# Residual add moved from the vector engine to accumulating DMAs, with a pixel-ordered output tile and beta map

A Trainium2 kernel in raw Bass, reviewed for correctness before it was run.

## The reference

~~~python
import numpy as np
import jax
import jax.numpy as jnp
def _softmax(x, axis=-1):
    return jax.nn.softmax(x, axis=axis)
def _gelu(x):
    return jax.nn.gelu(x, approximate=True)
def _silu(x):
    return jax.nn.silu(x)
def _sigmoid(x):
    return jax.nn.sigmoid(x)
def _layernorm(x, axis=-1, eps=1e-5):
    m = jnp.mean(x, axis=axis, keepdims=True)
    v = jnp.var(x, axis=axis, keepdims=True)
    return (x - m) / jnp.sqrt(v + eps)
def _scatter_add(tgt, idx, src, axis=0):
    return tgt.at[idx].add(src)
def _segment_sum(src, seg, n):
    return jax.ops.segment_sum(src, seg, n)
kernel_name = 'mk_conv_preact_d1_conv_nchw256_3b7cc1'
def setup_inputs(seed: int = 0):
    np.random.seed(seed)
    _w = jnp.asarray
    def _rec_inputs():
        import jax
        import jax.numpy as jnp
        _gk = jax.random.key(seed)
        x = -0.0003957 + 1 * jax.random.normal(jax.random.fold_in(_gk, 1), (16, 256, 56, 56), jnp.float32)
        return x
    x = _rec_inputs()
    def _L0_conv_setup():
        import jax, jax.numpy as jnp
        import numpy as np
        from jax import lax
        EPS = 0.0001
        K, STRIDE, PAD = (3, 1, 1)
        def _conv_nchw(x, w, stride, pad):
            return lax.conv_general_dilated(x, w, window_strides=(stride, stride), padding=[(pad, pad), (pad, pad)], dimension_numbers=('NCHW', 'OIHW', 'NCHW'))
        key = jax.random.key(seed)
        ks = jax.random.split(key, 6)
        N, C, H, W = (16, 256, 56, 56)
        Cout = 256
        return {'x': jax.random.normal(ks[0], (N, C, H, W), jnp.float32), 'bn_gamma': jax.random.uniform(ks[1], (C,), jnp.float32, 0.5, 1.5), 'bn_beta': jax.random.normal(ks[2], (C,), jnp.float32) * 0.1, 'conv_w': jax.random.normal(ks[3], (Cout, C, K, K), jnp.float32) * (1.0 / np.sqrt(C * K * K)), 'conv_b': jax.random.normal(ks[4], (Cout,), jnp.float32) * 0.01, 'beta_conv_b': jax.random.normal(ks[5], (1,), jnp.float32) * 0.01}
    _L0_conv_all = _L0_conv_setup()
    _L0_conv_in = {k: v for k, v in _L0_conv_all.items() if k in ('bn_gamma', 'bn_beta', 'conv_w', 'conv_b', 'beta_conv_b', )}
    del _L0_conv_all
    return {
        "x": x,
        "L0_conv_bn_gamma": _L0_conv_in["bn_gamma"],
        "L0_conv_bn_beta": _L0_conv_in["bn_beta"],
        "L0_conv_conv_w": _L0_conv_in["conv_w"],
        "L0_conv_conv_b": _L0_conv_in["conv_b"],
        "L0_conv_beta_conv_b": _L0_conv_in["beta_conv_b"],
    }
def reference(x, L0_conv_bn_gamma, L0_conv_bn_beta, L0_conv_conv_w, L0_conv_conv_b, L0_conv_beta_conv_b):
    import jax
    import jax.numpy as jnp
    def _L0_conv_ref(x, bn_gamma, bn_beta, conv_w, conv_b, beta_conv_b):
        import jax, jax.numpy as jnp
        import numpy as np
        from jax import lax
        EPS = 0.0001
        K, STRIDE, PAD = (3, 1, 1)
        def _conv_nchw(x, w, stride, pad):
            return lax.conv_general_dilated(x, w, window_strides=(stride, stride), padding=[(pad, pad), (pad, pad)], dimension_numbers=('NCHW', 'OIHW', 'NCHW'))
        mean = jnp.mean(x, axis=(0, 2, 3), keepdims=True)
        var = jnp.mean(jnp.square(x - mean), axis=(0, 2, 3), keepdims=True)
        xn = (x - mean) * lax.rsqrt(var + EPS)
        xn = xn * bn_gamma[None, :, None, None] + bn_beta[None, :, None, None]
        t = jnp.where(xn >= 0.0, 1.0, 0.0)
        t = jnp.where(xn <= 0.0, -1.0, t).astype(xn.dtype)
        xc = jnp.clip(xn, -1.0, 1.0)
        c_sum = jnp.sum(xc * t, axis=1, keepdims=True)
        c_cnt = jnp.sum(jnp.abs(t), axis=1, keepdims=True)
        y = _conv_nchw(t, conv_w, STRIDE, PAD) + conv_b[None, :, None, None]
        ones_k = jnp.ones((1, 1, K, K), x.dtype)
        b_sum = _conv_nchw(c_sum, ones_k, STRIDE, PAD) + beta_conv_b[0]
        b_cnt = _conv_nchw(c_cnt, ones_k, STRIDE, PAD) + beta_conv_b[0]
        beta_map = b_sum / b_cnt
        return y * beta_map
    def _gn(v, G=32, eps=1e-5):
        B_, C_, H_, W_ = v.shape
        g = v.reshape(B_, G, C_ // G, H_, W_)
        m = jnp.mean(g, axis=(2, 3, 4), keepdims=True)
        s = jnp.var(g, axis=(2, 3, 4), keepdims=True)
        return ((g - m) / jnp.sqrt(s + eps)).reshape(v.shape)
    def _ln_c(v, eps=1e-6):
        m = jnp.mean(v, axis=1, keepdims=True)
        s = jnp.var(v, axis=1, keepdims=True)
        return (v - m) / jnp.sqrt(s + eps)
    def _ln_t(v, eps=1e-5):
        m = jnp.mean(v, axis=-1, keepdims=True)
        s = jnp.var(v, axis=-1, keepdims=True)
        return (v - m) / jnp.sqrt(s + eps)
    def _to_tokens(v):
        B_, C_, H_, W_ = v.shape
        return v.reshape(B_, C_, H_ * W_).transpose(0, 2, 1)
    def _from_tokens(t, like):
        B_, C_, H_, W_ = like.shape
        return t.transpose(0, 2, 1).reshape(B_, C_, H_, W_)
    x = x + _L0_conv_ref(_gn(x), L0_conv_bn_gamma, L0_conv_bn_beta, L0_conv_conv_w, L0_conv_conv_b, L0_conv_beta_conv_b)
    return x
_drawn_inputs = setup_inputs
def setup_inputs(seed=0):
    import zlib
    import numpy as np
    out = dict(_drawn_inputs(seed))
    spreads = {}
    factors = {'L0_conv_conv_b': 8.0}
    for name, (base, spread) in spreads.items():
        noise = np.random.default_rng([zlib.crc32(name.encode()), seed]).standard_normal(out[name].shape)
        drawn = base * np.exp(spread * noise) if base else spread * noise
        out[name] = jnp.asarray(drawn.astype(out[name].dtype))
    for name, factor in factors.items():
        out[name] = (out[name] * factor).astype(out[name].dtype)
    return out
~~~

## The kernel before

This version passed the check below.

Parts that the change does not touch are left out, as marked.

~~~python
from contextlib import ExitStack
import concourse.bass as bass
from concourse import mybir
F32 = mybir.dt.float32
F16 = mybir.dt.float16
U32 = mybir.dt.uint32
ALU = mybir.AluOpType
ACT = mybir.ActivationFunctionType
AX = mybir.AxisListType
P = 128
NI, C, H, W = 16, 256, 56, 56
CT = C // P
HR = H // 2
HPX = HR * W
J = W // 4
N = HR * J
NX = N + J
K6 = 6
G4 = 2 * CT
UP = 60
GROUP = 8
GN_EPS, BN_EPS = 1e-5, 1e-4
SROWS = 7
SN = SROWS * W
SCH = HPX // SN
VPLANE = {0: 0, 5: 1, 1: 2, 2: 3, 3: 4, 4: 5}
BANKS = (1, 3, 2, 4, 0, 5)
C_GROUP, C_SEL, C_TRI, C_COUNT = 0, P, P + 15, P + 15 + P
C_FOLD = C_COUNT + W
C_WIDTH = C_FOLD + 32
SQ = 32
NB = HPX // SQ
LAST_PARTS = ((G4 * NI - 1, 0, N // 2), (G4 * NI, N // 2, N))
def conv_preact(nc, x, w_t, gamma, beta, conv_b, beta_b, consts, sum_rows, map_rows, out):
# ... lines 35 to 38 left out
    with ExitStack() as ctx:
        def sb(name, shape, dt=F32):
            return ctx.enter_context(nc.sbuf_tensor(name, shape, dt))
        def sem(name):
            return ctx.enter_context(nc.semaphore(name))
        xb = sb("xb", [P, 2, CT, 2, HPX])
        U = sb("U", [P, CT, 2, K6, 3, C], F16)
        V = sb("V", [P, 2, CT, K6, (H + 2) * J], F16)
        u = sb("u", [P, 2, HR + 1, UP], F16)
        T = sb("T", [P, K6, NX], F16)
        T4 = sb("T4", [P, 4, NX], F16)
        cq = sb("cq", [P, 4, NX], F16)
        aq = sb("aq", [P, 2, NX], F16)
        r = sb("r", [P, CT, HPX + W])
        ssum = sb("ssum", [P, HPX])
        parts = sb("parts", [P, 2, HPX], F16)
        turned = parts[:, :, :].rearrange("p a f -> p (a f)").bitcast(F32)
        quarter = sb("quarter", [P, 2, NB])
        sel = sb("sel", [P, 15], F16)
        bmap = sb("bmap", [P, 2, HPX])
        m13 = sb("m13", [P, 2, N])
        sd = sb("sd", [P, 4, N])
        y = sb("y", [P, 2, 4, N])
        cs8 = sb("cs8", [2 * SCH, SN])
        cs49 = sb("cs49", [NB, 2, SQ])
        crow = sb("crow", [H, W + 2])
        hsum = sb("hsum", [H, 2, W])
        bm = sb("bm", [H, 4, J])
        rcount = sb("rcount", [H, W])
        cst = sb("cst", [P, C_WIDTH])
        vec = sb("vec", [P, 3, CT])
        bb = sb("bb", [P, 1])
        one = sb("one", [1, 1])
        inv_s = sb("inv_s", [P, CT])
        neg_inv = sb("neg_inv", [P, CT])
        st = sb("st", [P, 2, CT, 8, 6])
        mark = sb("mark", [P, 2, CT])
        mvt = sb("mvt", [P, 2, CT, 2])
        mv = sb("mv", [P, NI, CT, 2])
        AB = sb("AB", [P, NI, 2, CT])
        eps = sb("eps", [P, 2])
        ab = sb("ab", [P, 2, 2, CT])
        spare = y[:, :, :, :].rearrange("p a i n -> p (a i n)")
        tmp = spare[:, 0:8 * NI * CT].rearrange("p (k s) -> p k s", k=8)
        bnv = spare[:, 8 * NI * CT:8 * (NI + 1) * CT].rearrange("p (k c) -> p k c", k=8)
        scratch = V[:, :, :, :, :].rearrange("p a c k n -> p (a c k n)").bitcast(F32)
        wt = scratch[:, 0:CT * 9 * C].rearrange("p (c a b o) -> p c a b o", c=CT, a=3, b=3)
        wtmp = scratch[:, CT * 9 * C:CT * 9 * C + 6 * 3 * C].rearrange("p (k a o) -> p k a o", k=6, a=3)
        mxb, scl = (scratch[:, (CT * 9 + 18 + k) * C:(CT * 9 + 18 + k + 1) * C] for k in range(2))
        acc = ctx.enter_context(nc.psum_tensor("acc", [P, K6, 512], F32))
        csum = ctx.enter_context(nc.psum_tensor("csum", [P, 512], F32))
        box = ctx.enter_context(nc.psum_tensor("box", [P, 512], F32))
        w_in = [sem(f"w_in{c}") for c in range(CT)]
        vec_in, cst_in = sem("vec_in"), sem("cst_in")
        x_in = [[sem(f"x_in{a}{g}") for g in range(G4)] for a in range(2)]
        x_out = [[sem(f"x_out{a}{g}") for g in range(G4)] for a in range(2)]
        stats_read, aggr_done, mv_done = sem("stats_read"), sem("aggr_done"), sem("mv_done")
        wmax, wall, wrow, wscale = sem("wmax"), sem("wall"), sem("wrow"), sem("wscale")
        w_pool, w_act, scale_ready = sem("w_pool"), sem("w_act"), sem("scale_ready")
        step, dev_ready, grp = sem("step"), sem("dev_ready"), sem("grp")
        var_ready, root_out, coef_ready = (
            sem(s) for s in ("var_ready", "root_out", "coef_ready"))
        pads, weights_ready = sem("pads"), sem("weights_ready")
        ab_ready, u_ready, u1_ready, t_ready, cq_done, aq_done, v_ready = (
            sem(s) for s in ("ab_ready", "u_ready", "u1_ready", "t_ready", "cq_done", "aq_done", "v_ready"))
        hi_ready, lo_ready = sem("hi_ready"), sem("lo_ready")
        turned_done, quarter_ready = sem("turned_done"), sem("quarter_ready")
        xn_ready, clip, abs_done, q_ready, s_ready, cs_done, cs8_ready, cs_stored, crow_in = (
            sem(s) for s in ("xn_ready", "clip", "abs_done", "q_ready", "s_ready", "cs_done", "cs8_ready",
                             "cs_stored", "crow_in"))
        hpart, hsum_ready, box_done, bm_ready, bm_stored = (
            sem(s) for s in ("hpart", "hsum_ready", "box_done", "bm_ready", "bm_stored"))
        bmap_in = [sem(f"bmap_in{h}") for h in range(2)]
        m13_done, m24_done, m05_done, ev13, sd_done, y05_done, y_done, scaled, added = (
            sem(s) for s in ("m13_done", "m24_done", "m05_done", "ev13", "sd_done", "y05_done",
                             "y_done", "scaled", "added"))
        WA = 12
        WP = 15
        STAT_LOADS = 16 * (NI // 2)
        def arrived(n, parity):
            return STAT_LOADS + 8 * (n - parity)
        def at_least(eng, s, value):
            if not (isinstance(value, int) and value <= 0):
                eng.wait_ge(s, value)
        def chunk(a, g):
            return xb[:, a, g % 2, g // 2, :]
        def x_and_y(a, g, lo, hi):
            return (chunk(a, g)[:, 4 * lo:4 * hi].rearrange("p (r j i) -> p r j i", j=J, i=4),
                    y[:, g % 2, :, lo:hi].rearrange("p i (r j) -> p r j i", j=J))
        def rows_of(m, g):
            halo = isinstance(m, int) and m == 0
            return (HR * (g // 2) + halo * (g // 2), HR + (-halo if g // 2 else halo))
        def turned_until(m, h):
            return 2 * m + h - 1
        block = ctx.enter_context(nc.Block())
        @block.sync
        def _(sp):
            def stat_loads(i, even):
                for o, a in enumerate((1, 0)):
                    for g in range(G4):
                        if not isinstance(i, int):
                            sp.wait_ge(stats_read, 8 * i - 8 + G4 * o + g + 1)
                        sp.dma_start(chunk(a, g), x_v[even + a, g % 2, g // 2])\
                          .then_inc(x_in[a][g], 16)
            for c in range(CT):
                sp.dma_start(wt[:, c], w_v[:, c].rearrange("p (a b o) -> p a b o", a=3, b=3)).then_inc(w_in[c], 16)
            stat_loads(0, NI - 2)
            with sp.Fori(1, NI // 2) as i:
                stat_loads(i, i * -2 + (NI - 2))
            def crow_load(m):
                sp.wait_ge(cs8_ready, m + 1)
                if isinstance(m, int) and m == 0:
                    sp.dma_start(sum_rows[m].rearrange("(k f) -> k f", f=SN), cs8[:, :]).then_inc(cs_stored, 16)
                else:
                    sp.dma_start(sum_rows[m].rearrange("(h k f) -> k h f", h=2, f=SQ), cs49[:, :, :])\
                      .then_inc(cs_stored, 16)
                sp.wait_ge(cs_stored, 16 * m + 16)
                at_least(sp, hsum_ready, m)
                sp.dma_start(crow[:, 1:W + 1], sum_rows[m].rearrange("(r w) -> r w", w=W)).then_inc(crow_in, 16)
            def store(n, a, g):
                sp.wait_ge(added, 4 * n + g + 1)
                sp.dma_start(out_v[n, g % 2, g // 2], chunk(a, g)).then_inc(x_out[a][g], 16)
            def load(n, a, g, pair, ahead):
                src = x_v[n] if pair is None else x_pairs[pair + ahead // 2, ahead % 2]
                sp.wait_ge(x_out[a][g], 8 * (n - a))
                sp.dma_start(chunk(a, g), src[g % 2, g // 2]).then_inc(x_in[a][g], 16)
            def image(n, a, loads, last_loads, prep, first=False, pair=None):
                sp.wait_ge(bm_ready, n + 1)
                sp.dma_start(map_rows[n].rearrange("(h i r j) -> h r i j", h=2, i=4, r=HR)[0],
                             bm[0:HR]).then_inc(bm_stored, 16)
                sp.dma_start(map_rows[n].rearrange("(h i r j) -> h r i j", h=2, i=4, r=HR)[1],
                             bm[HR:H]).then_inc(bm_stored, 16)
                sp.wait_ge(bm_stored, 32 * n + 32)
                for h in range(2):
                    if not first:
                        sp.wait_ge(scaled, 4 * n - 2 + 2 * h)
                    sp.dma_start(bmap[:, h, :],
                                 map_rows[bass.ds(n, 1), h * HPX:(h + 1) * HPX].to_broadcast([P, HPX]))\
                      .then_inc(bmap_in[h], 16)
                if not first:
                    store(n - 1, 1 - a, 3)
                    if last_loads:
                        load(n + 1, 1 - a, 3, pair, 2 - a)
                for g in range(3):
                    if prep and g == 2:
                        crow_load(n + 1)
                    store(n, a, g)
                    if loads:
                        load(n + 2, a, g, pair, 3 - a)
            crow_load(0)
            image(0, 0, loads=True, last_loads=False, prep=True, first=True)
            with sp.Fori(0, (NI - 4) // 2) as i:
                image(2 * i + 1, 1, loads=True, last_loads=True, prep=True, pair=i)
                image(2 * i + 2, 0, loads=True, last_loads=True, prep=True, pair=i)
            image(NI - 3, 1, loads=True, last_loads=True, prep=True)
            image(NI - 2, 0, loads=False, last_loads=True, prep=True)
            image(NI - 1, 1, loads=False, last_loads=False, prep=False)
            for s, lo, hi in LAST_PARTS:
                sp.wait_ge(added, s + 1)
                sp.dma_start(out_v[NI - 1, 1, 1][:, 4 * lo:4 * hi], chunk(1, 3)[:, 4 * lo:4 * hi])\
                  .then_inc(x_out[1][3], 16)
            for a in range(2):
                for g in range(G4):
                    sp.wait_ge(x_out[a][g], 16 * (NI // 2 + (a == 1 and g == 3)))
        @block.gpsimd
        def _(pool):
            done = [0]
            def after_own():
                pool.wait_ge(w_pool, done[0])
            def signal(ins):
                ins.then_inc(w_pool, 1)
                done[0] += 1
            pool.wait_ge(wmax, 1)
            nc.gpsimd.partition_all_reduce(mxb[:, :], scl[:, :], P, bass.bass_isa.ReduceOp.max)\
              .then_inc(wall, 1)
            pool.wait_ge(wscale, 1)
            for ci in range(CT):
                w0, w1, w2 = (wt[:, ci, :, d, :] for d in range(3))
                E, PP, Q, G0, G2, HH = (wtmp[:, k] for k in range(6))
                for dy in range(3):
                    signal(nc.gpsimd.tensor_tensor(
                        wt[:, ci, dy], wt[:, ci, dy], scl[:, None, :].to_broadcast([P, 3, C]), ALU.mult))
                if ci:
                    pool.wait_ge(w_act, WA * ci)
                after_own()
                signal(nc.gpsimd.tensor_tensor(E, w0, w2, ALU.add))
                after_own()
                signal(nc.gpsimd.tensor_tensor(PP, E, w1, ALU.add))
                signal(nc.gpsimd.tensor_tensor(Q, E, w1, ALU.subtract))
                pool.wait_ge(w_act, WA * ci + 3)
                signal(nc.gpsimd.tensor_tensor(G0, G0, G2, ALU.add))
                after_own()
                signal(nc.gpsimd.tensor_tensor(G2, G0, HH, ALU.add))
                signal(nc.gpsimd.tensor_tensor(HH, G0, HH, ALU.subtract))
                for o, (k, src) in enumerate(((0, w0), (5, w2), (1, PP), (2, Q), (3, G2), (4, HH))):
                    pool.wait_ge(w_act, WA * ci + 6 + o + 1)
                    signal(nc.gpsimd.tensor_tensor(U[:, ci, 1, k], src, U[:, ci, 0, k], ALU.subtract))
            after_own()
            pool.wait_ge(scale_ready, 1)
            for a in range(2):
                for ci in range(CT):
                    for e in (0, (H + 1) * J):
                        last = nc.gpsimd.memset(V[:, a, ci, :, e:e + J], 0.0)
                        last.then_inc(weights_ready, 1)
            def sum_rest(m, h):
                pool.wait_ge(hi_ready, 2 * m + h + 1)
                at_least(pool, cs_done, 2 * m + h)
                nc.gpsimd.tensor_tensor(parts[:, 1], ssum[:, :], parts[:, 0], ALU.subtract).then_inc(lo_ready, 1)
            sum_rest(0, 0)
            sum_rest(0, 1)
        @block.scalar
        def _(act):
            act.dma_start(cst[:, :], consts).then_inc(cst_in, 16)
            for k, v in enumerate((gamma, beta, conv_b)):
                act.dma_start(vec[:, k, :], v).then_inc(vec_in, 16)
            act.dma_start(bb[:, :], beta_b.to_broadcast([P, 1])).then_inc(vec_in, 16)
            for ci in range(CT):
                w0, w1, w2 = (wt[:, ci, :, d, :] for d in range(3))
                E, PP, Q, G0, G2, HH = (wtmp[:, k] for k in range(6))
                base = WP * ci
                act.wait_ge(w_pool, base + 3)
                nc.scalar.activation(G0, w0, ACT.Copy, scale=1 / 24).then_inc(w_act, 1)
                nc.scalar.activation(G2, w2, ACT.Copy, scale=1 / 6).then_inc(w_act, 1)
# ... lines 262 to 277 left out
            def coefficients(m, a):
                src = AB[:, m:m + 1] if isinstance(m, int) else AB[:, bass.ds(m, 1)]
                nc.scalar.activation(ab[:, a:a + 1], src, ACT.Copy).then_inc(ab_ready, 1)
                act.wait_ge(ab_ready, m + 1)
            def signs(m, a, g):
# ... lines 283 to 285 left out
                act.wait_ge(x_in[a][g], arrived(m, a))
                if rows > HR:
                    act.wait_ge(x_in[a][g + 2], arrived(m, a))
                by_vector = isinstance(m, int) and s == 1
                if not by_vector:
                    at_least(act, t_ready, 3 * s)
                    nc.scalar.activation(
                        u[:, 0, 0:rows, 1:W + 1],
                        xb[:, a, c, :, :].rearrange("p h (r w) -> p (h r) w", w=W)[:, row:row + rows],
                        ACT.Sign, scale=ab[:, a, 0, c:c + 1], bias=ab[:, a, 1, c:c + 1]).then_inc(u_ready, 1)
                at_least(act, cq_done, s)
                at_least(act, aq_done, s)
                if by_vector:
                    act.wait_ge(u1_ready, 1)
                else:
                    act.wait_ge(u_ready, 1 if isinstance(m, int) and s == 0 else s)
                col = lambda first, step, count: u[:, int(by_vector), 0:rows, first:first + 4 * J].rearrange(
                    "p r (j q) -> p q r j", q=4)[:, 0:(count - 1) * step + 1:step]
                view = lambda t: t[:, :, 0:rows * J].rearrange("p q (r j) -> p q r j", j=J)
# ... lines 305 to 307 left out
            def absolute(m, a, g):
                c, h = g % 2, g // 2
                act.wait_ge(x_in[a][g], arrived(m, a))
                at_least(act, s_ready, 2 * m + h)
                nc.scalar.activation(r[:, c, 0:HPX], chunk(a, g), ACT.Abs, scale=ab[:, a, 0, c:c + 1],
                                     bias=ab[:, a, 1, c:c + 1]).then_inc(abs_done, 1)
                if c == 1:
# ... lines 315 to 317 left out
            def sum_high(m, h):
                act.wait_ge(s_ready, 2 * m + h + 1)
                at_least(act, cs_done, 2 * m + h)
                nc.scalar.activation(parts[:, 0], ssum[:, :], ACT.Copy).then_inc(hi_ready, 1)
            def channel_sums(m):
                act.wait_ge(cs_done, 2 * m + 2)
                at_least(act, cs_stored, 16 * m)
                if isinstance(m, int) and m == 0:
                    to, of = cs8[:, :], csum[0:2 * SCH, 0:SN]
                else:
                    to, of = cs49[:, :, :].rearrange("p h f -> p (h f)"), csum[0:NB, 0:2 * SQ]
                nc.scalar.activation(to, of, ACT.Copy, bias=float(P)).then_inc(cs8_ready, 1)
            def evacuate(n, g, part=None):
                s, lo, hi = part or (4 * n + g, 0, N)
                act.wait_ge(m13_done, s + 1)
                at_least(act, sd_done, 2 * s)
                scale = inv_s[:, g % 2:g % 2 + 1]
                nc.scalar.activation(m13[:, 0, lo:hi], acc[:, 0, lo:hi], ACT.Identity, scale=scale,
                                     bias=vec[:, 2, g % 2:g % 2 + 1]).then_inc(ev13, 1)
                nc.scalar.activation(m13[:, 1, lo:hi], acc[:, 1, lo:hi], ACT.Copy, scale=scale).then_inc(ev13, 1)
            act.wait_ge(coef_ready, 1)
            act.wait_ge(pads, 5)
# ... lines 340 to 378 left out
        def _(pe):
# ... lines 380 to 411 left out
            def boxed(n):
                pe.wait_ge(hsum_ready, n + 1)
                at_least(pe, bm_ready, n)
                nc.tensor.matmul(box[:, 0:W], cst[0:H, C_TRI:C_TRI + P], hsum[:, 1, :],
                                 start=True, stop=True).then_inc(box_done, 1)
            def products(n, a, g, pair, part=None):
                h, co = g // 2, g % 2
                s, lo, hi = part or (4 * n + g, 0, N)
                free, count = ((ev13, 2), (sd_done, 2), (y05_done, 1))[pair]
                at_least(pe, free, count * s)
                for b in (2 * pair, 2 * pair + 1):
                    k = BANKS[b]
                    for ci in range(CT):
                        for dy in range(3):
                            at = (HR * h + dy) * J
                            for digits in range(2):
                                last = nc.tensor.matmul(
# ... lines 429 to 431 left out
                                    stop=(ci == CT - 1 and dy == 2 and digits == 1))
                last.then_inc((m13_done, m24_done, m05_done)[pair], 1)
            def image(n, a):
                pe.wait_ge(v_ready, 4 * n + 4)
# ... lines 436 to 474 left out
        def _(dve):
# ... lines 476 to 490 left out
            def statistics(i, last=False):
                for o, a in enumerate((1, 0)):
# ... lines 493 to 498 left out
                    for c in range(CT):
                        dve.wait_ge(stats_read, 8 * i + G4 * o + 3 + c)
                        nc.vector.memset(mark[:, a, c:c + 1], 0.0)
                        nc.vector.bn_aggr(mv[:, a, c, :] if last else mvt[:, a, c, :], st[:, a, c])\
# ... lines 503 to 512 left out
            chain(nc.vector.tensor_scalar(scl[:, :], scl[:, :], 2.0 ** 14, None, ALU.mult))
            nc.vector.tensor_scalar(mxb[:, :], mxb[:, :], 2.0 ** -14, None, ALU.mult).then_inc(wrow, 1)
            nc.vector.memset(crow[:, 0:1], 0.0).then_inc(wscale, 1)
            dve.wait_ge(scale_ready, 1)
            chain(nc.vector.tensor_copy(inv_s[:, :], box[:, 0:CT]))
            nc.vector.tensor_scalar(neg_inv[:, :], inv_s[:, :], -1.0, None, ALU.mult).then_inc(scale_ready, 1)
            dve.wait_ge(cst_in, 16)
            dve.wait_ge(vec_in, 64)
# ... lines 521 to 545 left out
            chain(nc.vector.tensor_tensor(d, mean, csum[:, 0:NI * CT], ALU.subtract))
            nc.vector.tensor_tensor(d2, d, d, ALU.mult).then_inc(dev_ready, 1)
            nc.vector.tensor_copy(mg, csum[:, 0:NI * CT])
            dve.wait_ge(root_out, 1)
# ... lines 550 to 557 left out
            chain(nc.vector.tensor_tensor(gm, gm, gm, ALU.mult))
            chain(nc.vector.tensor_tensor(gm, gm, av, ALU.add))
            nc.vector.tensor_reduce(vs, by_c(gm), AX.X, ALU.add).then_inc(var_ready, 1)
            dve.wait_ge(var_ready, 1)
            nc.vector.tensor_scalar(bv, vs, 1.0 / NI, BN_EPS, ALU.mult, ALU.add)
            dve.wait_ge(root_out, 2)
            inverse_root(bv, rs, bt, vec[:, 0, :])
            nc.vector.scalar_tensor_tensor(out=off, in0=mu, scalar=-1.0 / NI, in1=rs,
                                           op0=ALU.mult, op1=ALU.mult)
            of_ab = lambda k: AB[:, :, k, :].rearrange("p n c -> p c n")
            chain(nc.vector.tensor_tensor(of_ab(0), by_c(a_), all_n(rs), ALU.mult))
            nc.vector.tensor_tensor(off, off, vec[:, 1, :], ALU.add)
            chain(nc.vector.tensor_tensor(of_ab(1), of_ab(0), by_c(mg), ALU.mult))
            nc.vector.tensor_tensor(of_ab(1), all_n(off), of_ab(1), ALU.subtract).then_inc(coef_ready, 1)
            def transform(m, a, g):
# ... lines 573 to 575 left out
                vk = lambda k, count=1: V[:, a, c, VPLANE[k]:VPLANE[k] + count, at:at + n]
                if not (isinstance(m, int) and m == 0):
                    dve.wait_ge(m05_done, 4 * m - 4)
                at_least(dve, v_ready, s)
                dve.wait_ge(t_ready, 3 * s + 2)
                nc.vector.tensor_tensor(cq[:, :, 0:n], T[:, 0:4, 0:n], T4[:, :, 0:n], ALU.subtract)\
# ... lines 582 to 587 left out
                nc.vector.scalar_tensor_tensor(out=vk(1), in0=cq[:, 2:3, 0:n], scalar=6.0, in1=cq[:, 1:2, 0:n],
                                               op0=ALU.add, op1=ALU.add)
                nc.vector.tensor_tensor(vk(2), cq[:, 2:3, 0:n], cq[:, 1:2, 0:n], ALU.subtract)
                dve.wait_ge(aq_done, s + 1)
                nc.vector.tensor_tensor(vk(3), aq[:, 0:1, 0:n], aq[:, 1:2, 0:n], ALU.add)
                nc.vector.tensor_tensor(vk(4), aq[:, 0:1, 0:n], aq[:, 1:2, 0:n], ALU.subtract)\
                  .then_inc(v_ready, 1)
            def normalized(h):
                at_least(dve, s_ready, h)
                for c in (1, 0):
                    with_signs = h == 0 and c == 1
                    count = HPX + (W if with_signs else 0)
                    for part in (h, 1) if with_signs else (h,):
                        dve.wait_ge(x_in[0][2 * part + c], arrived(0, 0))
                    nc.vector.tensor_scalar(
                        r[:, c, 0:count], xb[:, 0, c, :, :].rearrange("p h f -> p (h f)")[:, h * HPX:h * HPX + count],
                        AB[:, 0, 0, c:c + 1], AB[:, 0, 1, c:c + 1], ALU.mult, ALU.add).then_inc(xn_ready, 1)
                    if with_signs:
                        dve.wait_ge(xn_ready, 1)
                        nc.vector.tensor_scalar(u[:, 1, :, 1:W + 1], r[:, 1, :].rearrange("p (r w) -> p r w", w=W),
                                                0.0, None, ALU.is_gt).then_inc(u1_ready, 1)
            def magnitudes(h):
                dve.wait_ge(xn_ready, 2 * h + 2)
                for c in (1, 0):
                    nc.vector.tensor_scalar(r[:, c, 0:HPX].bitcast(U32), r[:, c, 0:HPX].bitcast(U32), 0x7FFFFFFF,
                                            None, ALU.bitwise_and).then_inc(clip, 1)
            def clipped(h):
                dve.wait_ge(clip, 3 * h + 1)
                nc.vector.tensor_scalar(r[:, 1, 0:HPX], r[:, 1, 0:HPX], 1.0, 1.0, ALU.min, ALU.subtract)\
                  .then_inc(clip, 1)
            def clipped_sum(h):
                dve.wait_ge(clip, 3 * h + 3)
                at_least(dve, lo_ready, h)
                nc.vector.scalar_tensor_tensor(out=ssum[:, :], in0=r[:, 0, 0:HPX], scalar=1.0, in1=r[:, 1, 0:HPX],
                                               op0=ALU.min, op1=ALU.add).then_inc(s_ready, 1)
            def pair_sum(m, h):
                dve.wait_ge(abs_done, 4 * (m - 1) + 2 * h + 1)
                dve.wait_ge(q_ready, 2 * (m - 1) + h + 1)
                if isinstance(m, int) and m == 1 and h == 0:
                    dve.wait_ge(lo_ready, 2)
                else:
# ... lines 629 to 631 left out
            def turn(m, h):
# ... lines 633 to 638 left out
                dve.wait_ge(turned_done, turned_until(m, h))
                nc.vector.tensor_reduce(quarter[:, h, :], turned.rearrange("p (b i) -> p b i", i=SQ), AX.X, ALU.add)\
                  .then_inc(quarter_ready, 1)
            def columns(n):
                dve.wait_ge(crow_in, 16 * n + 16)
                nc.vector.tensor_tensor(hsum[:, 0, :], crow[:, 0:W], crow[:, 1:W + 1], ALU.add)\
                  .then_inc(hpart, 1)
                dve.wait_ge(hpart, n + 1)
                at_least(dve, box_done, n)
                nc.vector.tensor_tensor(hsum[:, 1, :], hsum[:, 0, :], crow[:, 2:W + 2], ALU.add)\
                  .then_inc(hsum_ready, 1)
            def beta_map(n):
                dve.wait_ge(box_done, n + 1)
                at_least(dve, bm_stored, 32 * n)
                nc.vector.scalar_tensor_tensor(
                    out=bm[:, :, :].rearrange("p i j -> p j i"),
                    in0=box[0:H, 0:W].rearrange("p (j i) -> p j i", i=4), scalar=bb[0:H, :],
                    in1=rcount[:, :].rearrange("p (j i) -> p j i", i=4), op0=ALU.add, op1=ALU.mult)\
                  .then_inc(bm_ready, 1)
            def sums_and_differences(n, g, part=None):
                co = g % 2
                s, lo, hi = part or (4 * n + g, 0, N)
                at_least(dve, y_done, s)
                dve.wait_ge(m24_done, s + 1)
                dve.wait_ge(ev13, 2 * s + 2)
                for k, scale in ((0, inv_s), (2, neg_inv)):
                    nc.vector.scalar_tensor_tensor(
                        out=sd[:, k:k + 2, lo:hi], in0=acc[:, 2:4, lo:hi], scalar=scale[:, co:co + 1],
                        in1=m13[:, :, lo:hi],
                        op0=ALU.mult, op1=ALU.add).then_inc(sd_done, 1)
            def outputs(n, g, part=None):
                co = g % 2
                s, lo, hi = part or (4 * n + g, 0, N)
                yb, sdb = y[:, g % 2, :, lo:hi], sd[:, :, lo:hi]
                dve.wait_ge(m05_done, s + 1)
                dve.wait_ge(sd_done, 2 * s + 2)
                if not isinstance(n, int) or 2 <= s < G4 * NI:
                    dve.wait_ge(added, s - 1)
                nc.vector.scalar_tensor_tensor(
                    out=yb[:, 0:4:3], in0=acc[:, 4:6, lo:hi], scalar=inv_s[:, co:co + 1], in1=sdb[:, 0:4:2],
                    op0=ALU.mult, op1=ALU.add).then_inc(y05_done, 1)
                nc.vector.scalar_tensor_tensor(out=yb[:, 1], in0=sdb[:, 3], scalar=2.0, in1=sdb[:, 2],
                                               op0=ALU.mult, op1=ALU.add)
                nc.vector.scalar_tensor_tensor(out=yb[:, 2], in0=sdb[:, 1], scalar=4.0, in1=sdb[:, 0],
                                               op0=ALU.mult, op1=ALU.add)
                dve.wait_ge(y05_done, s + 1)
                nc.vector.tensor_tensor(yb[:, 0], yb[:, 0], sdb[:, 1], ALU.add)
                nc.vector.scalar_tensor_tensor(out=yb[:, 3], in0=sdb[:, 3], scalar=8.0, in1=yb[:, 3],
                                               op0=ALU.mult, op1=ALU.add).then_inc(y_done, 1)
            def scale_outputs(n, a, g, part=None):
                h = g // 2
                s, lo, hi = part or (4 * n + g, 0, N)
                yb = y[:, g % 2, :, lo:hi]
                dve.wait_ge(y_done, s + 1)
                dve.wait_ge(bmap_in[h], 16 * n + 16)
                nc.vector.tensor_tensor(yb, yb, bmap[:, h, :].rearrange("p (i n) -> p i n", i=4)[:, :, lo:hi],
                                        ALU.mult).then_inc(scaled, 1)
                dve.wait_ge(scaled, s + 1)
                xv, yv = x_and_y(a, g, lo, hi)
                nc.vector.tensor_tensor(xv, xv, yv, ALU.add).then_inc(added, 1)
            def finish(n, a, g):
                outputs(n, g)
                scale_outputs(n, a, g)
            dve.wait_ge(weights_ready, 2 * 2 * CT)
            dve.wait_ge(coef_ready, 1)
            normalized(0)
            transform(0, 0, 0)
            magnitudes(0)
            transform(0, 0, 1)
            clipped(0)
            clipped_sum(0)
            normalized(1)
            magnitudes(1)
            clipped(1)
            transform(0, 0, 2)
            clipped_sum(1)
            transform(0, 0, 3)
            def image(n, a, prep=True):
                for g in range(G4):
                    if g == 0:
                        finish(n - 1, 1 - a, 3)
                        columns(n)
                    elif prep and g == 3:
                        outputs(n, 2)
                        turn(n + 1, 1)
                        scale_outputs(n, a, 2)
                    else:
                        finish(n, a, g - 1)
                    if prep:
                        transform(n + 1, 1 - a, g)
                    if g == 0:
                        beta_map(n)
                    if prep and g == 1:
                        turn(n + 1, 0)
                    if prep or g < 3:
                        sums_and_differences(n, g)
                    if prep and g % 2 == 0:
                        pair_sum(n + 1, g // 2)
            sums_and_differences(0, 0)
            outputs(0, 0)
            transform(1, 1, 0)
            sums_and_differences(0, 1)
            columns(0)
            transform(1, 1, 1)
            outputs(0, 1)
            beta_map(0)
            pair_sum(1, 0)
            transform(1, 1, 2)
            sums_and_differences(0, 2)
            scale_outputs(0, 0, 0)
            scale_outputs(0, 0, 1)
            turn(1, 0)
            pair_sum(1, 1)
            outputs(0, 2)
            transform(1, 1, 3)
            turn(1, 1)
            scale_outputs(0, 0, 2)
            sums_and_differences(0, 3)
            with dve.Fori(0, (NI - 2) // 2) as i:
                image(2 * i + 1, 1)
                image(2 * i + 2, 0)
            image(NI - 1, 1, prep=False)
            for part in LAST_PARTS:
                sums_and_differences(NI - 1, 3, part)
                outputs(NI - 1, 3, part)
                scale_outputs(NI - 1, 1, 3, part)
def kernel(x, L0_conv_bn_gamma, L0_conv_bn_beta, L0_conv_conv_w, L0_conv_conv_b, L0_conv_beta_conv_b):
    import numpy as np
    import concourse.bacc as bacc
    from concourse.bass_utils import run_bass_kernel_spmd
    def column(v):
        return np.ascontiguousarray(np.asarray(v).reshape(CT, P).T)
    k = np.arange(P)
    group = (k[:, None] // GROUP == k[None, :] // GROUP).astype(np.float32) / GROUP
    consts = np.zeros((P, C_WIDTH), np.float32)
    consts[:, C_GROUP:C_GROUP + P] = group
    consts[:, C_SEL + 7] = 1.0
    consts[k, C_FOLD + k % SQ] = 1.0
    rows = np.arange(H)
    consts[:H, C_TRI:C_TRI + H] = abs(rows[:, None] - rows[None, :]) <= 1
    near = 3.0 - (rows == 0) - (rows == H - 1)
    consts[:H, C_COUNT:C_COUNT + W] = near[:, None] * near[None, :]
    w = np.asarray(L0_conv_conv_w)
    arrays = {
# ... lines 783 to 791 left out
    args = {name: nc.dram_tensor(name, v.shape, F32, kind="ExternalInput").ap() for name, v in arrays.items()}
    sum_rows = nc.dram_tensor("sum_rows", (NI, H * W), F32, kind="Internal").ap()
    map_rows = nc.dram_tensor("map_rows", (NI, H * W), F32, kind="Internal").ap()
    out = nc.dram_tensor("out", (NI, C, H, W), F32, kind="ExternalOutput").ap()
    conv_preact(nc, args["x"], args["w_t"], args["gamma"], args["beta"], args["conv_b"], args["beta_b"],
                args["consts"], sum_rows, map_rows, out)
    r = run_bass_kernel_spmd(nc, [arrays], core_ids=[0])
    return r.results[0]["out"]
~~~

## The change

The version takes the final `x + y` off the vector engine. The GpSimd queue issues an accumulating DMA that adds the scaled output tile `y` into the resident `x` chunk, and the sync engine then stores that chunk. `y` becomes `[P, 2, N, 4]` and the beta map keeps plain row order, so the multiply, the accumulate and the map store all run on contiguous pixels. `added` becomes one semaphore per half of `y`, counted in DMA units of 16.

~~~diff
--- before.py
+++ after.py
@@ -57,14 +57,14 @@
         sel = sb("sel", [P, 15], F16)
         bmap = sb("bmap", [P, 2, HPX])
         m13 = sb("m13", [P, 2, N])
         sd = sb("sd", [P, 4, N])
-        y = sb("y", [P, 2, 4, N])
+        y = sb("y", [P, 2, N, 4])
         cs8 = sb("cs8", [2 * SCH, SN])
         cs49 = sb("cs49", [NB, 2, SQ])
         crow = sb("crow", [H, W + 2])
         hsum = sb("hsum", [H, 2, W])
-        bm = sb("bm", [H, 4, J])
+        bm = sb("bm", [H, W])
         rcount = sb("rcount", [H, W])
         cst = sb("cst", [P, C_WIDTH])
         vec = sb("vec", [P, 3, CT])
         bb = sb("bb", [P, 1])
@@ -77,9 +77,9 @@
         mv = sb("mv", [P, NI, CT, 2])
         AB = sb("AB", [P, NI, 2, CT])
         eps = sb("eps", [P, 2])
         ab = sb("ab", [P, 2, 2, CT])
-        spare = y[:, :, :, :].rearrange("p a i n -> p (a i n)")
+        spare = y[:, :, :, :].rearrange("p a n i -> p (a n i)")
         tmp = spare[:, 0:8 * NI * CT].rearrange("p (k s) -> p k s", k=8)
         bnv = spare[:, 8 * NI * CT:8 * (NI + 1) * CT].rearrange("p (k c) -> p k c", k=8)
         scratch = V[:, :, :, :, :].rearrange("p a c k n -> p (a c k n)").bitcast(F32)
         wt = scratch[:, 0:CT * 9 * C].rearrange("p (c a b o) -> p c a b o", c=CT, a=3, b=3)
@@ -108,11 +108,11 @@
                              "cs_stored", "crow_in"))
         hpart, hsum_ready, box_done, bm_ready, bm_stored = (
             sem(s) for s in ("hpart", "hsum_ready", "box_done", "bm_ready", "bm_stored"))
         bmap_in = [sem(f"bmap_in{h}") for h in range(2)]
-        m13_done, m24_done, m05_done, ev13, sd_done, y05_done, y_done, scaled, added = (
-            sem(s) for s in ("m13_done", "m24_done", "m05_done", "ev13", "sd_done", "y05_done",
-                             "y_done", "scaled", "added"))
+        m13_done, m24_done, m05_done, ev13, sd_done, y05_done, y_done, scaled = (
+            sem(s) for s in ("m13_done", "m24_done", "m05_done", "ev13", "sd_done", "y05_done", "y_done", "scaled"))
+        added = [sem(f"added{b}") for b in range(2)]
         WA = 12
         WP = 15
         STAT_LOADS = 16 * (NI // 2)
         def arrived(n, parity):
@@ -121,11 +121,8 @@
             if not (isinstance(value, int) and value <= 0):
                 eng.wait_ge(s, value)
         def chunk(a, g):
             return xb[:, a, g % 2, g // 2, :]
-        def x_and_y(a, g, lo, hi):
-            return (chunk(a, g)[:, 4 * lo:4 * hi].rearrange("p (r j i) -> p r j i", j=J, i=4),
-                    y[:, g % 2, :, lo:hi].rearrange("p i (r j) -> p r j i", j=J))
         def rows_of(m, g):
             halo = isinstance(m, int) and m == 0
             return (HR * (g // 2) + halo * (g // 2), HR + (-halo if g // 2 else halo))
         def turned_until(m, h):
@@ -155,21 +152,18 @@
                 sp.wait_ge(cs_stored, 16 * m + 16)
                 at_least(sp, hsum_ready, m)
                 sp.dma_start(crow[:, 1:W + 1], sum_rows[m].rearrange("(r w) -> r w", w=W)).then_inc(crow_in, 16)
             def store(n, a, g):
-                sp.wait_ge(added, 4 * n + g + 1)
+                sp.wait_ge(added[g % 2], 16 * (2 * n + g // 2) + 16)
                 sp.dma_start(out_v[n, g % 2, g // 2], chunk(a, g)).then_inc(x_out[a][g], 16)
             def load(n, a, g, pair, ahead):
                 src = x_v[n] if pair is None else x_pairs[pair + ahead // 2, ahead % 2]
                 sp.wait_ge(x_out[a][g], 8 * (n - a))
                 sp.dma_start(chunk(a, g), src[g % 2, g // 2]).then_inc(x_in[a][g], 16)
             def image(n, a, loads, last_loads, prep, first=False, pair=None):
                 sp.wait_ge(bm_ready, n + 1)
-                sp.dma_start(map_rows[n].rearrange("(h i r j) -> h r i j", h=2, i=4, r=HR)[0],
-                             bm[0:HR]).then_inc(bm_stored, 16)
-                sp.dma_start(map_rows[n].rearrange("(h i r j) -> h r i j", h=2, i=4, r=HR)[1],
-                             bm[HR:H]).then_inc(bm_stored, 16)
-                sp.wait_ge(bm_stored, 32 * n + 32)
+                sp.dma_start(map_rows[n].rearrange("(r w) -> r w", w=W), bm[:, :]).then_inc(bm_stored, 16)
+                sp.wait_ge(bm_stored, 16 * n + 16)
                 for h in range(2):
                     if not first:
                         sp.wait_ge(scaled, 4 * n - 2 + 2 * h)
                     sp.dma_start(bmap[:, h, :],
@@ -192,10 +186,10 @@
                 image(2 * i + 2, 0, loads=True, last_loads=True, prep=True, pair=i)
             image(NI - 3, 1, loads=True, last_loads=True, prep=True)
             image(NI - 2, 0, loads=False, last_loads=True, prep=True)
             image(NI - 1, 1, loads=False, last_loads=False, prep=False)
-            for s, lo, hi in LAST_PARTS:
-                sp.wait_ge(added, s + 1)
+            for k, (s, lo, hi) in enumerate(LAST_PARTS):
+                sp.wait_ge(added[1], 16 * (2 * NI + k))
                 sp.dma_start(out_v[NI - 1, 1, 1][:, 4 * lo:4 * hi], chunk(1, 3)[:, 4 * lo:4 * hi])\
                   .then_inc(x_out[1][3], 16)
             for a in range(2):
                 for g in range(G4):
@@ -243,10 +237,26 @@
             def sum_rest(m, h):
                 pool.wait_ge(hi_ready, 2 * m + h + 1)
                 at_least(pool, cs_done, 2 * m + h)
                 nc.gpsimd.tensor_tensor(parts[:, 1], ssum[:, :], parts[:, 0], ALU.subtract).then_inc(lo_ready, 1)
+            def add_y(n, a, g, part=None):
+                s, lo, hi = part or (4 * n + g, 0, N)
+                pool.wait_ge(scaled, s + 1)
+                pool.dma_start(chunk(a, g)[:, 4 * lo:4 * hi], y[:, g % 2, lo:hi].rearrange("p n i -> p (n i)"),
+                               accum_op=ALU.add).then_inc(added[g % 2], 16)
             sum_rest(0, 0)
             sum_rest(0, 1)
+            for g in range(G4):
+                add_y(0, 0, g)
+            with pool.Fori(0, (NI - 2) // 2) as i:
+                for g in range(G4):
+                    add_y(2 * i + 1, 1, g)
+                for g in range(G4):
+                    add_y(2 * i + 2, 0, g)
+            for g in range(3):
+                add_y(NI - 1, 1, g)
+            for part in LAST_PARTS:
+                add_y(NI - 1, 1, 3, part)
         @block.scalar
         def _(act):
             act.dma_start(cst[:, :], consts).then_inc(cst_in, 16)
             for k, v in enumerate((gamma, beta, conv_b)):
@@ -648,13 +658,12 @@
                 nc.vector.tensor_tensor(hsum[:, 1, :], hsum[:, 0, :], crow[:, 2:W + 2], ALU.add)\
                   .then_inc(hsum_ready, 1)
             def beta_map(n):
                 dve.wait_ge(box_done, n + 1)
-                at_least(dve, bm_stored, 32 * n)
+                at_least(dve, bm_stored, 16 * n)
                 nc.vector.scalar_tensor_tensor(
-                    out=bm[:, :, :].rearrange("p i j -> p j i"),
-                    in0=box[0:H, 0:W].rearrange("p (j i) -> p j i", i=4), scalar=bb[0:H, :],
-                    in1=rcount[:, :].rearrange("p (j i) -> p j i", i=4), op0=ALU.add, op1=ALU.mult)\
+                    out=bm[:, :], in0=box[0:H, 0:W], scalar=bb[0:H, :], in1=rcount[:, :],
+                    op0=ALU.add, op1=ALU.mult)\
                   .then_inc(bm_ready, 1)
             def sums_and_differences(n, g, part=None):
                 co = g % 2
                 s, lo, hi = part or (4 * n + g, 0, N)
@@ -668,13 +677,13 @@
                         op0=ALU.mult, op1=ALU.add).then_inc(sd_done, 1)
             def outputs(n, g, part=None):
                 co = g % 2
                 s, lo, hi = part or (4 * n + g, 0, N)
-                yb, sdb = y[:, g % 2, :, lo:hi], sd[:, :, lo:hi]
+                yb, sdb = y[:, g % 2, lo:hi].rearrange("p n i -> p i n"), sd[:, :, lo:hi]
                 dve.wait_ge(m05_done, s + 1)
                 dve.wait_ge(sd_done, 2 * s + 2)
-                if not isinstance(n, int) or 2 <= s < G4 * NI:
-                    dve.wait_ge(added, s - 1)
+                if not isinstance(n, int) or s >= 2:
+                    dve.wait_ge(added[g % 2], 16 * (2 * n + g // 2))
                 nc.vector.scalar_tensor_tensor(
                     out=yb[:, 0:4:3], in0=acc[:, 4:6, lo:hi], scalar=inv_s[:, co:co + 1], in1=sdb[:, 0:4:2],
                     op0=ALU.mult, op1=ALU.add).then_inc(y05_done, 1)
                 nc.vector.scalar_tensor_tensor(out=yb[:, 1], in0=sdb[:, 3], scalar=2.0, in1=sdb[:, 2],
@@ -684,22 +693,18 @@
                 dve.wait_ge(y05_done, s + 1)
                 nc.vector.tensor_tensor(yb[:, 0], yb[:, 0], sdb[:, 1], ALU.add)
                 nc.vector.scalar_tensor_tensor(out=yb[:, 3], in0=sdb[:, 3], scalar=8.0, in1=yb[:, 3],
                                                op0=ALU.mult, op1=ALU.add).then_inc(y_done, 1)
-            def scale_outputs(n, a, g, part=None):
+            def scale_outputs(n, g, part=None):
                 h = g // 2
                 s, lo, hi = part or (4 * n + g, 0, N)
-                yb = y[:, g % 2, :, lo:hi]
+                yb = y[:, g % 2, lo:hi].rearrange("p n i -> p (n i)")
                 dve.wait_ge(y_done, s + 1)
                 dve.wait_ge(bmap_in[h], 16 * n + 16)
-                nc.vector.tensor_tensor(yb, yb, bmap[:, h, :].rearrange("p (i n) -> p i n", i=4)[:, :, lo:hi],
-                                        ALU.mult).then_inc(scaled, 1)
-                dve.wait_ge(scaled, s + 1)
-                xv, yv = x_and_y(a, g, lo, hi)
-                nc.vector.tensor_tensor(xv, xv, yv, ALU.add).then_inc(added, 1)
-            def finish(n, a, g):
+                nc.vector.tensor_tensor(yb, yb, bmap[:, h, 4 * lo:4 * hi], ALU.mult).then_inc(scaled, 1)
+            def finish(n, g):
                 outputs(n, g)
-                scale_outputs(n, a, g)
+                scale_outputs(n, g)
             dve.wait_ge(weights_ready, 2 * 2 * CT)
             dve.wait_ge(coef_ready, 1)
             normalized(0)
             transform(0, 0, 0)
@@ -715,16 +720,16 @@
             transform(0, 0, 3)
             def image(n, a, prep=True):
                 for g in range(G4):
                     if g == 0:
-                        finish(n - 1, 1 - a, 3)
+                        finish(n - 1, 3)
                         columns(n)
                     elif prep and g == 3:
                         outputs(n, 2)
                         turn(n + 1, 1)
-                        scale_outputs(n, a, 2)
+                        scale_outputs(n, 2)
                     else:
-                        finish(n, a, g - 1)
+                        finish(n, g - 1)
                     if prep:
                         transform(n + 1, 1 - a, g)
                     if g == 0:
                         beta_map(n)
@@ -744,25 +749,25 @@
             beta_map(0)
             pair_sum(1, 0)
             transform(1, 1, 2)
             sums_and_differences(0, 2)
-            scale_outputs(0, 0, 0)
-            scale_outputs(0, 0, 1)
+            scale_outputs(0, 0)
+            scale_outputs(0, 1)
             turn(1, 0)
             pair_sum(1, 1)
             outputs(0, 2)
             transform(1, 1, 3)
             turn(1, 1)
-            scale_outputs(0, 0, 2)
+            scale_outputs(0, 2)
             sums_and_differences(0, 3)
             with dve.Fori(0, (NI - 2) // 2) as i:
                 image(2 * i + 1, 1)
                 image(2 * i + 2, 0)
             image(NI - 1, 1, prep=False)
             for part in LAST_PARTS:
                 sums_and_differences(NI - 1, 3, part)
                 outputs(NI - 1, 3, part)
-                scale_outputs(NI - 1, 1, 3, part)
+                scale_outputs(NI - 1, 3, part)
 def kernel(x, L0_conv_bn_gamma, L0_conv_bn_beta, L0_conv_conv_w, L0_conv_conv_b, L0_conv_beta_conv_b):
     import numpy as np
     import concourse.bacc as bacc
     from concourse.bass_utils import run_bass_kernel_spmd
~~~

## The check

The check is the build for the chip, then a run in the instruction-level simulator with its race detector on. The run must end, and the outputs must be finite and agree with the reference within bounds. The ways it can end:

A. it passes
B. a data race: two accesses to the same memory (SBUF, PSUM or DRAM) that nothing orders, a PSUM bank conflict among them
C. a semaphore race: a wait that different increments can meet, or an increment or clear that is not ordered with a wait and can change what the wait sees
D. deadlock or hang: instructions wait on each other for ever, whether the build finds the cycle, the simulator stops, or the run times out
E. NaN or inf turns up in an output or on the way
F. wrong values: finite, but they differ from the reference by more than the check allows
G. a read of memory that was never written or still holds another tile's data, or an access out of bounds
H. the build refuses the kernel: no space, an operand or instruction that the hardware rules do not allow, or a check of the builder such as low-precision accumulation
I. the chip stops the program with an error

## The review, before the run

**Layout.** `y` is now `[P, 2, N, 4]`. Index `4*(r*J + j) + i` equals `56*r + 4*j + i`, which is the pixel order of `chunk(a, g)`. `bm` is `[H, W]` and is stored as `(r w)`; `bmap[:, h, :]` reads `h*HPX:(h+1)*HPX`, the same order. The slice `4*lo:4*hi` agrees across chunk, map and output. Byte sizes of `y` and `bm` are unchanged, so SBUF space is too. Safe.

**Map store.** There is now one DMA per image. The waits `16 * n + 16` on sync and `16 * n` in `beta_map` match it.

**Accumulate operands.** Both sides are fp32 in SBUF, 128 partitions by 1568 elements, issued from GpSimd, which is the queue that may accumulate. No element is named twice.

**`xb` chunk.** The accumulate waits `pool.wait_ge(scaled, s + 1)`. The vector engine reaches that increment only after the transforms and `pair_sum` of image n. Those waited on the scalar engine's sign and absolute reads, which waited on `x_in`. The store waits on `added`, and the next load waits on `x_out`. Ordered.

**`y` reuse.** `outputs(n, g)` waits `added[g % 2] >= 16 * (2 * n + g // 2)`, so every earlier accumulate of that half has landed. For s = 2 the value is 16, met by `add_y(0, 0, 0)`. For `finish(14, 3)` it is 16*29: 28 from images 0 to 13 plus one from image 14. The two last parts use disjoint, contiguous ranges of `y`.

The four planes of `y` are now interleaved, and `yb[:, 0]` is read after unsynchronised writes to `yb[:, 1]` and `yb[:, 2]`. The elements are disjoint, so this matters only to a detector that compares bounding ranges.

**Trips and deadlock.** Pool issues 4 adds for image 0, 7 trips of 8, then 3 and 2: 65 in all. `scaled` also reaches 65, in the same order. For the adds Pool waits only on `scaled`, and each vector wait on `added` concerns a tile scaled earlier in program order. No cycle found.

**Semaphore `added[b]`.** The increments now come from DMAs. The Trainium skill's page "DMA: Bandwidth & Descriptors" says a DMA's 16 increments arrive from independently finishing engines. If two DMAs in flight share a semaphore, a wait for the first can be filled partly by the second. Therefore each wait on an intermediate count needs at most one DMA in flight on that semaphore, unless it takes the total of those in flight.

In the steady state this holds. The next accumulate of one parity needs its `scaled` increment, which follows `outputs`, which waited for the previous accumulate of that parity.

At `LAST_PARTS` it does not hold. Both parts use n = 15, g = 3 and the same semaphore `added[1]`. Before them the count is 16*31 = 496. Part 0 (s = 63) waits 496 in `outputs`. Part 1 (s = 64) computes `16 * (2 * n + g // 2)` again and also waits 496, not 512.

Nothing on the vector, PE, scalar or Pool path to part 1's DMA waits for part 0's accumulate to land. Pool issues it as soon as `scaled` reaches 65. Meanwhile sync waits `sp.wait_ge(added[1], 16 * (2 * NI + k))`, which is 512 for k = 0. Eight increments from each DMA also make 512, so the store of `chunk(1, 3)[:, 0:784]` could start on half-added data.

In the old version `added` was incremented in order by vector instructions, so the same pattern of waits was sound. The paired last stores on `x_out[1][3]` are harmless because only their total is awaited.

Part 0's DMA may well finish first in simulated time, but no dependency requires it. A detector that follows ordering should name the wait at 512 on `added1`. It would stay silent only if it treats completions on one queue as ordered.

Least trusted place: the two `LAST_PARTS` accumulates sharing `added[1]`.

Chances: A 24%, B 7%, C 60%, D 2%, E 1%, F 2%, G 1%, H 3%, I 0%.

Forecast: C

## The result

The version failed with a semaphore race.

~~~text
SemaphoreRace: Pool (I-600) increments semaphore 174:added1 from 512 to 528 and is not ordered after SP (I-452)'s wait for it >= 512, which can be met by Pool (I-598) (incremented it to 512) and also by this update: on hardware the wait may pass after either.
~~~

## The repair

A later version passed the same check. Against the failing version:

~~~diff
--- before.py
+++ after.py
@@ -105,18 +105,19 @@
         turned_done, quarter_ready = sem("turned_done"), sem("quarter_ready")
         xn_ready, clip, abs_done, q_ready, s_ready, cs_done, cs8_ready, cs_stored, crow_in = (
             sem(s) for s in ("xn_ready", "clip", "abs_done", "q_ready", "s_ready", "cs_done", "cs8_ready",
                              "cs_stored", "crow_in"))
         hpart, hsum_ready, box_done, bm_ready, bm_stored = (
             sem(s) for s in ("hpart", "hsum_ready", "box_done", "bm_ready", "bm_stored"))
         bmap_in = [sem(f"bmap_in{h}") for h in range(2)]
         m13_done, m24_done, m05_done, ev13, sd_done, y05_done, y_done, scaled = (
             sem(s) for s in ("m13_done", "m24_done", "m05_done", "ev13", "sd_done", "y05_done", "y_done", "scaled"))
+        last_added = sem("last_added")
         added = [sem(f"added{b}") for b in range(2)]
         WA = 12
         WP = 15
         STAT_LOADS = 16 * (NI // 2)
         def arrived(n, parity):
             return STAT_LOADS + 8 * (n - parity)
         def at_least(eng, s, value):
             if not (isinstance(value, int) and value <= 0):
                 eng.wait_ge(s, value)
@@ -181,20 +182,20 @@
                         load(n + 2, a, g, pair, 3 - a)
             crow_load(0)
             image(0, 0, loads=True, last_loads=False, prep=True, first=True)
             with sp.Fori(0, (NI - 4) // 2) as i:
                 image(2 * i + 1, 1, loads=True, last_loads=True, prep=True, pair=i)
                 image(2 * i + 2, 0, loads=True, last_loads=True, prep=True, pair=i)
             image(NI - 3, 1, loads=True, last_loads=True, prep=True)
             image(NI - 2, 0, loads=False, last_loads=True, prep=True)
             image(NI - 1, 1, loads=False, last_loads=False, prep=False)
-            for k, (s, lo, hi) in enumerate(LAST_PARTS):
-                sp.wait_ge(added[1], 16 * (2 * NI + k))
+            for (s, lo, hi), landed, value in zip(LAST_PARTS, (added[1], last_added), (32 * NI, 16)):
+                sp.wait_ge(landed, value)
                 sp.dma_start(out_v[NI - 1, 1, 1][:, 4 * lo:4 * hi], chunk(1, 3)[:, 4 * lo:4 * hi])\
                   .then_inc(x_out[1][3], 16)
             for a in range(2):
                 for g in range(G4):
                     sp.wait_ge(x_out[a][g], 16 * (NI // 2 + (a == 1 and g == 3)))
         @block.gpsimd
         def _(pool):
             done = [0]
             def after_own():
@@ -232,36 +233,32 @@
             for a in range(2):
                 for ci in range(CT):
                     for e in (0, (H + 1) * J):
                         last = nc.gpsimd.memset(V[:, a, ci, :, e:e + J], 0.0)
                         last.then_inc(weights_ready, 1)
             def sum_rest(m, h):
                 pool.wait_ge(hi_ready, 2 * m + h + 1)
                 at_least(pool, cs_done, 2 * m + h)
                 nc.gpsimd.tensor_tensor(parts[:, 1], ssum[:, :], parts[:, 0], ALU.subtract).then_inc(lo_ready, 1)
-            def add_y(n, a, g, part=None):
+            def add_y(n, a, g, part=None, landed=None):
                 s, lo, hi = part or (4 * n + g, 0, N)
                 pool.wait_ge(scaled, s + 1)
                 pool.dma_start(chunk(a, g)[:, 4 * lo:4 * hi], y[:, g % 2, lo:hi].rearrange("p n i -> p (n i)"),
-                               accum_op=ALU.add).then_inc(added[g % 2], 16)
+                               accum_op=ALU.add).then_inc(landed or added[g % 2], 16)
             sum_rest(0, 0)
             sum_rest(0, 1)
             for g in range(G4):
                 add_y(0, 0, g)
-            with pool.Fori(0, (NI - 2) // 2) as i:
-                for g in range(G4):
-                    add_y(2 * i + 1, 1, g)
-                for g in range(G4):
-                    add_y(2 * i + 2, 0, g)
-            for g in range(3):
-                add_y(NI - 1, 1, g)
-            for part in LAST_PARTS:
-                add_y(NI - 1, 1, 3, part)
+            for n in range(1, NI):
+                for g in range(4 if n < NI - 1 else 3):
+                    add_y(n, n % 2, g)
+            for part, landed in zip(LAST_PARTS, (added[1], last_added)):
+                add_y(NI - 1, 1, 3, part, landed)
         @block.scalar
         def _(act):
             act.dma_start(cst[:, :], consts).then_inc(cst_in, 16)
             for k, v in enumerate((gamma, beta, conv_b)):
                 act.dma_start(vec[:, k, :], v).then_inc(vec_in, 16)
             act.dma_start(bb[:, :], beta_b.to_broadcast([P, 1])).then_inc(vec_in, 16)
             for ci in range(CT):
                 w0, w1, w2 = (wt[:, ci, :, d, :] for d in range(3))
                 E, PP, Q, G0, G2, HH = (wtmp[:, k] for k in range(6))
~~~

## Which parts matter

Each of these was run through the same check:

- only the part of the repair at lines 114 to 114 (from `added = [sem(f"added{b}") for b in range(2)]`) of the failing version: failed with a semaphore race, as before
- only the part of the repair at lines 241 to 241 (from `def add_y(n, a, g, part=None):`) of the failing version: failed with a semaphore race, as before
- the repair without its part at lines 190 to 191 (from `for k, (s, lo, hi) in enumerate(LAST_PARTS):`) of the failing version: deadlocked ("DeadlockException: Deadlock detected! / simulate(): machine quiescent with 5 timeline(s) still parked — deadlock: /   core 0 I-3576: parked on SemWait { wait: SyncWait { sync_type: semaphore, id: 97, ant_name: Some("barrier_Pool_Activation_PE_DVE_SP_release"), wait_mode: sem_ge_imm, wait_value: Some(1), wait_reg: None }, receive_overhead_ns: 4 }")
- the repair without its part at lines 245 to 245 (from `accum_op=ALU.add).then_inc(added[g % 2], 16)`) of the failing version: failed with a semaphore race, as before
- the repair without its part at lines 250 to 258 (from `with pool.Fori(0, (NI - 2) // 2) as i:`) of the failing version: failed with a semaphore race, as before

## Why

The fault is in the two `LAST_PARTS` accumulates of the last tile and the sync waits paired with them. Both parts use n = 15 and g = 3, so `then_inc(added[g % 2], 16)` sends both to `added[1]`.

Count the odd-g accumulates. Image 0 gives 2, images 1 to 14 give 28, and g = 1 of image 15 gives 1: 31 DMAs, or 496. Part 0 then takes the semaphore from 496 to 512, and part 1 from 512 to 528. The message prints 512 as the value after I-598 and 512 to 528 for I-600.

The wait for 512 is `sp.wait_ge(added[1], 16 * (2 * NI + k))` with k = 0. No `store` call waits for that value on `added[1]`, because `store` is called for the last image, n = 15, with g = 0 to 2, and g = 1 waits for 496.

Nothing makes part 1's DMA follow the landing of part 0's. `add_y` waits only for `scaled`, which is 64 for part 0 and 65 for part 1. Before that, `outputs` waits for `16 * (2 * n + g // 2)`. It does not depend on the part, so it is 496 both times, and already met when part 1 comes to it. Pool can therefore issue part 1 while part 0 is in flight, and the wait for 512 can be filled by increments of either.

Elsewhere the same wait is strong enough. Before a half of `y` is rewritten, `outputs` waits until the previous accumulate of that parity has landed. So one DMA at a time is in flight per semaphore. In the version before, `added` rose by 1 per vector instruction, in vector order, and that version passed.

The repair gives part 1 its own semaphore, `last_added`. `added[1]` then ends at 512, so its wait for `32 * NI` means that all 32 DMAs have landed. `last_added` receives one DMA and is awaited at 16. This is a cure: each store's wait now covers the accumulate whose bytes it reads.

The run parts agree:

- The declaration alone, or the new `add_y` signature alone, fails as before. Neither redirects an increment.
- Without `landed or added[g % 2]`, the argument is ignored and the race stays.
- Without lines 250 to 258, no caller passes `landed`, part 1 still goes to `added[1]`, and the race stays.
- Without lines 190 to 191, sync's second wait, later in code order than its wait for 512, still asks `added[1]` for 528. Part 1's increment now goes to `last_added`, so `added[1]` stops at 512 and the wait can never be met. The printed line shows only a timeline parked on a barrier, so this reading rests on the count.

Lines 250 to 258 mix two changes: passing `landed` to the last parts, and replacing `pool.Fori` with an unrolled Python loop. No run separates them. Both DMAs in the message come after the loop, so the unrolling looks unrelated to it. Keeping `pool.Fori` and changing only the routing is not run, and whether the loop form would draw another complaint is not settled.

The layout change of `y` and `bm` plays no part in the message. The repair leaves it alone, and the repaired version passes.

## On a chip

Yes, it could do harm. The Trainium skill's page "DMA: Bandwidth & Descriptors" says that a DMA's 16 increments come from independently finishing engines, and that two DMAs in flight on one semaphore can satisfy a wait before the first has landed. The store of the first 784 pixels of the last chunk could then read some `x` without `y` added, giving finite wrong values; how often the two DMAs overlap in time is not shown.

## The review in hindsight

The review was right in letter and in place. The deciding step was to state the condition, "each wait on an intermediate count needs at most one DMA in flight on that semaphore, unless it takes the total of those in flight", and then test it separately for the steady state and for `LAST_PARTS`. Evaluating `16 * (2 * n + g // 2)` for both parts gave 496 twice. Sync's k = 0 value gave 512, the number in the message.

It also said why the earlier version was sound with the same shape of wait: those increments came in order from vector instructions.

One sentence is too broad. Under **`y` reuse** it says "so every earlier accumulate of that half has landed". For s = 64 that is false, as its own later paragraph shows; there it is the disjoint ranges that keep part 1's writes clear of part 0's accumulate. It left open whether the detector treats completions on one queue as ordered, and the message settles that it does not for this pair.

## What to carry to other kernels

When work moves from an engine instruction to a DMA, recheck every wait on the semaphore it increments: an intermediate count sound for in-order increments of 1 may not be sound with two DMAs in flight. For each intermediate wait that does not take the total of the DMAs in flight, find the line that keeps the next DMA on that semaphore from being issued before the previous one lands. Do this separately for split tails, where an index formula may give both pieces the same wait value. If no such line exists, add one, let the wait take the total, or give each DMA in flight its own semaphore; in the last case move the increment and its wait together: moving only the increment deadlocked here.
